# A change to a kernel

A Trainium2 kernel in raw Bass for eight cores. Each change is traced through the code before it is run; then its result is given, and at the end why.

## The inputs

From the reference program:

~~~python
kernel_name = 'mk_seq_preln_d1_jaxref_1024_1d2050'
def setup_inputs(seed: int = 0):
    np.random.seed(seed)
    _w = jnp.asarray
    def _L0_attn_setup():
        import jax, jax.numpy as jnp
        import numpy as np
        import math
        from functools import partial
        N_HEAD = 16
        CHUNK = 64
        key = jax.random.key(seed)
        ks = jax.random.split(key, 5)
        B, T, D = (4, 4096, 1024)
        s = 0.02
        return {'x': jax.random.normal(ks[0], (B, T, D), jnp.float32), 'Wq': jax.random.normal(ks[1], (D, D), jnp.float32) * s, 'Wk': jax.random.normal(ks[2], (D, D), jnp.float32) * s, 'Wv': jax.random.normal(ks[3], (D, D), jnp.float32) * s, 'Wo': jax.random.normal(ks[4], (D, D), jnp.float32) * s, 'alpha_raw': jnp.zeros((1, N_HEAD, 1, 1), jnp.float32), 'beta_raw': jnp.zeros((1, N_HEAD, 1, 1), jnp.float32)}
    _L0_attn_in = _L0_attn_setup()
    def _L0_ffn_setup():
        import jax, jax.numpy as jnp
        import numpy as np
        DM, NE, ES, ESZ = (1024, 16, 4, 64)
        BATCH, SEQ = (8, 2048)
        key = jax.random.key(seed)
        k = jax.random.split(key, 5)
        scale = 0.02
        return {'x': jax.random.normal(k[0], (BATCH, SEQ, DM), dtype=jnp.float32), 'controller': jax.random.normal(k[1], (DM, NE, ES), dtype=jnp.float32) * scale, 'f1': jax.random.normal(k[2], (DM, NE, ES, ESZ), dtype=jnp.float32) * scale, 'f2': jax.random.normal(k[3], (NE, ES, ESZ, DM), dtype=jnp.float32) * scale, 'bias': jax.random.normal(k[4], (NE, ES, ESZ), dtype=jnp.float32) * scale}
    _L0_ffn_in = _L0_ffn_setup()
    _d = {
        "L0_attn_x": _L0_attn_in["x"],
        "L0_attn_Wq": _L0_attn_in["Wq"],
        "L0_attn_Wk": _L0_attn_in["Wk"],
        "L0_attn_Wv": _L0_attn_in["Wv"],
        "L0_attn_Wo": _L0_attn_in["Wo"],
        "L0_attn_alpha_raw": _L0_attn_in["alpha_raw"],
        "L0_attn_beta_raw": _L0_attn_in["beta_raw"],
        "L0_ffn_controller": _L0_ffn_in["controller"],
        "L0_ffn_f1": _L0_ffn_in["f1"],
        "L0_ffn_f2": _L0_ffn_in["f2"],
        "L0_ffn_bias": _L0_ffn_in["bias"],
    }
    _x0 = _d["L0_attn_x"]
    _d["L0_attn_x"] = jax.random.normal(jax.random.fold_in(jax.random.key(seed), 1), (16, 2048, 1024), dtype=_x0.dtype)
    del _x0
    return _d
~~~

## The kernel

This version passes the check below. Parts that the changes do not touch are left out, as marked.

~~~python
import numpy as np
from contextlib import ExitStack
import concourse.bass as bass
import concourse.mybir as mybir
from concourse.bass_utils import run_bass_kernel_spmd
F32 = mybir.dt.float32
BF16 = mybir.dt.bfloat16
AF = mybir.ActivationFunctionType
ALU = mybir.AluOpType
AX = mybir.AxisListType.X
NCORE = 8
TC = 4096
D = 1024
NH = 16
NT = 32
NCONST = 16 * 15
PREP = 13
NY = 6
NR = 9
class Signal:
    def __init__(self, sem):
        self.sem = sem
        self.n = 0
    def on(self, ins, by=1):
        ins.then_inc(self.sem, by)
        self.n += by
        return self.n
def hrow(h):
    return (h % 2) * 8 + h // 2
def build_nc():
    nc = bass.Bass("TRN2", target_bir_lowering=False)
    ap = {}
    def din(name, shape):
        ap[name] = nc.dram_tensor(name, shape, F32, kind="ExternalInput").ap()
        return ap[name]
# ... lines 36 to 40 left out
    ctrl_h = din("ctrl", [D, 64])
    f1_h = din("f1w", [4096, D])
    f2_h = din("f2w", [4096, D])
    bias_h = din("bias", [128, 32])
    araw_h = din("araw", [128, 8])
    braw_h = din("braw", [128, 8])
    ident_h = din("ident", [128, 128])
    maskj_h = din("maskj", [64, 64])
    masklo_h = din("masklo", [64, 64])
# ... lines 50 to 52 left out
    out_h = nc.dram_tensor("out", [TC, D], F32, kind="ExternalOutput").ap()
    x1_d = nc.dram_tensor("x1d", [TC, D], BF16, kind="Internal").ap()
    f1_d = nc.dram_tensor("f1d", [4096, D], BF16, kind="Internal").ap()
    f2_d = nc.dram_tensor("f2d", [4096, D], BF16, kind="Internal").ap()
    with ExitStack() as ctx:
        def sb(stack, name, shape, dt=BF16):
            return stack.enter_context(nc.sbuf_tensor(name, shape, dt))
        def ps(stack, name, shape, dt=F32):
            return stack.enter_context(nc.psum_tensor(name, shape, dt))
        def sem(name):
            return ctx.enter_context(nc.semaphore(name))
        ident_bf = sb(ctx, "ident_bf", [128, 128])
        ones1 = sb(ctx, "ones1", [1, 128], F32)
        cst = sb(ctx, "cst", [128, 4], F32)
        tie_sb = sb(ctx, "tie_sb", [1, 128], F32)
        ctrl_sb = sb(ctx, "ctrl_sb", [128, 512])
        bias_sb = sb(ctx, "bias_sb", [128, 32], F32)
        gmask_sb = sb(ctx, "gmask_sb", [128, 8])
        phase_a(nc, ctx, sb, ps, sem, locals())
        phase_b(nc, ctx, sb, ps, sem, locals())
    return nc
def phase_a(nc, ctx, sb, ps, sem, env):
    x_h, x1_d = env["x_h"], env["x1_d"]
    wq_h, wk_h, wv_h, wo_h = env["wq_h"], env["wk_h"], env["wv_h"], env["wo_h"]
    ident_bf, cst, ones1 = env["ident_bf"], env["cst"], env["ones1"]
    tie_sb, ctrl_sb, bias_sb, gmask_sb = env["tie_sb"], env["ctrl_sb"], env["bias_sb"], env["gmask_sb"]
    f1_d, f2_d, f1_h, f2_h = env["f1_d"], env["f2_d"], env["f1_h"], env["f2_h"]
    s_const = sem("s_const")
    s_wk = sem("s_wk")
    s_wv = sem("s_wv")
    s_wq = sem("s_wq")
    s_wo = sem("s_wo")
    s_x = [sem(f"s_xin{b}") for b in range(3)]
    s_xr = [sem(f"s_xres{b}") for b in range(2)]
    s_x1st = [sem(f"s_x1st{b}") for b in range(2)]
    s_cast = sem("s_cast")
    s_prep = sem("s_prep")
    s_esig = sem("s_esig")
    s_stat = sem("s_stat")
    s_ln = sem("s_ln")
# ... lines 93 to 112 left out
    s_pa = sem("s_pa")
    s_a = sem("s_a")
    s_ai = sem("s_ai")
    s_pb = sem("s_pb")
# ... lines 117 to 128 left out
    s_ptm = sem("s_ptm")
    s_pden = sem("s_pden")
    s_lden = sem("s_lden")
    s_rec = sem("s_rec")
    s_pn = sem("s_pn")
# ... lines 134 to 138 left out
    with ExitStack() as pa:
# ... lines 140 to 145 left out
        mj = sb(pa, "mj", [128, 64])
        eye2 = sb(pa, "eye2", [128, 64])
        onesblk = sb(pa, "onesblk", [128, 128])
        ab_sb = sb(pa, "ab_sb", [128, 16], F32)
        nega = sb(pa, "nega", [128, 8], F32)
        b01 = sb(pa, "b01", [128, 8], F32)
        x_sb = [sb(pa, f"x{b}", [128, 1024], F32) for b in range(3)]
        xr_sb = [sb(pa, f"xr{b}", [128, 1024], F32) for b in range(2)]
# ... lines 154 to 168 left out
        A = [sb(pa, f"A{k}", [128, 1024]) for k in range(5)]
        AI = [sb(pa, f"AI{k}", [128, 1024]) for k in range(6)]
        B = [sb(pa, f"B{k}", [128, 1024]) for k in range(5)]
        W = [sb(pa, f"W{k}", [128, 1024]) for k in range(2)]
        Wf = sb(pa, "Wf", [128, 1024])
        RHS = sb(pa, "RHS", [128, 1024])
# ... lines 175 to 177 left out
        PT = sb(pa, "PT", [128, 1024])
        rden = sb(pa, "rden", [128, 1024], F32)
        Pn = sb(pa, "Pn", [128, 1024])
        o_fm = sb(pa, "o_fm", [128, 1024])
# ... lines 182 to 185 left out
        psW = ps(pa, "psW", [128, 1024])
        psY = ps(pa, "psY", [128, 1024])
        psT = psD0[:, :].bitcast(BF16)
        def heads(ap):
            return ap.rearrange("p (h c) -> p h c", c=64)
        def by_mask(m):
            return m[:, :].unsqueeze(1).broadcast_to([128, 16, 64])
        def home(h, s, k):
            return s if h % 2 == 0 or k % 2 == 0 else 1 - s
        def sync(y):
            def load_x(t):
                y.dma_start(out=x_sb[t % 3][0:64, :], in_=x_h[t * 64:t * 64 + 64, :]).then_inc(s_x[t % 3], 16)
                y.dma_start(out=x_sb[t % 3][64:128, :],
                            in_=x_h[2048 + t * 64:2048 + t * 64 + 64, :]).then_inc(s_x[t % 3], 16)
            def load_xr(t):
                y.dma_start(out=xr_sb[t % 2][0:64, :], in_=x_h[t * 64:t * 64 + 64, :]).then_inc(s_xr[t % 2], 16)
                y.dma_start(out=xr_sb[t % 2][64:128, :],
                            in_=x_h[2048 + t * 64:2048 + t * 64 + 64, :]).then_inc(s_xr[t % 2], 16)
            def store_x1(t):
                y.wait_ge(s_x1, 2 * t + 2)
                y.dma_start(out=x1_d[t * 128:t * 128 + 128, :], in_=x1_sb[t % 2][:]).then_inc(s_x1st[t % 2], 16)
            load_x(0)
            load_x(1)
            load_x(2)
            load_xr(0)
            load_xr(1)
            for i in range(-2, NT + 3):
                if i + 5 < NT:
                    y.wait_ge(s_xn, i + 3)
                    load_x(i + 5)
                if 0 <= i - 3 < NT:
                    store_x1(i - 3)
                    if i - 1 < NT:
                        load_xr(i - 1)
            y.wait_ge(s_x1st[0], 16 * (NT // 2))
            y.wait_ge(s_x1st[1], 16 * (NT // 2))
        def pool(g):
            g.dma_start(out=ident_bf[:], in_=env["ident_h"]).then_inc(s_const, 16)
            for w_sb, w_h, s_land in ((wk_sb, wk_h, s_wk),):
                g.dma_start(out=w_sb[:, :].rearrange("p (c n) -> p c n", c=8),
                            in_=w_h.rearrange("(c p) n -> p c n", p=128)).then_inc(s_land, 16)
            g.dma_start(out=ab_sb[:, 0:8], in_=env["araw_h"]).then_inc(s_const, 16)
            g.dma_start(out=ab_sb[:, 8:16], in_=env["braw_h"]).then_inc(s_const, 16)
            for m_sb, m_h in ((mj, env["maskj_h"]), (mlo, env["masklo_h"]), (mup, env["maskup_h"]),
                              (eye2, env["ident_h"][0:64, 0:64])):
                g.dma_start(out=m_sb[0:64, :], in_=m_h).then_inc(s_const, 16)
                g.dma_start(out=m_sb[64:128, :], in_=m_h).then_inc(s_const, 16)
            g.dma_start(out=tie_sb[:], in_=env["tie_h"]).then_inc(s_const, 16)
            g.dma_start(out=ctrl_sb[:, :].rearrange("p (c n) -> p c n", c=8),
                        in_=env["ctrl_h"].rearrange("(c p) n -> p c n", p=128)).then_inc(s_const, 16)
            g.dma_start(out=bias_sb[:], in_=env["bias_h"]).then_inc(s_const, 16)
            g.dma_start(out=gmask_sb[:], in_=env["gmask_h"]).then_inc(s_const, 16)
            for w_sb, w_h, s_land in ((wv_sb, wv_h, s_wv), (wq_sb, wq_h, s_wq), (wo_sb, wo_h, s_wo)):
                g.dma_start(out=w_sb[:, :].rearrange("p (c n) -> p c n", c=8),
                            in_=w_h.rearrange("(c p) n -> p c n", p=128)).then_inc(s_land, 16)
            g.wait_ge(s_const, NCONST)
            g.wait_ge(s_prep, PREP)
            for i in range(0, NT + 3):
                u, e = i - 2, i - 3
                if i < 32:
                    c_h, c_d, r = (f1_h, f1_d, i // 2 * 256) if i % 2 == 0 else (f2_h, f2_d, i // 2 * 256)
                    g.dma_start(out=c_d[r:r + 256, :], in_=c_h[r:r + 256, :]).then_inc(s_cast, 16)
                if i < NT:
                    g.wait_ge(s_kraw, 2 * i + 2)
                    g.tensor_tensor(sq_sb[:], kraw[:], kraw[:], ALU.mult).then_inc(s_sq, 1)
                if 0 <= e < NT - 1:
                    g.wait_ge(s_m, e + 1)
                    g.tensor_tensor(Ms_sb[:, :].rearrange("p (s a c) -> p s a c", s=2, a=8),
                                    M_sb[:, :].rearrange("p (s a c) -> p s a c", s=2, a=8),
                                    b01[:, :].unsqueeze(1).unsqueeze(3).broadcast_to([128, 2, 8, 64]),
                                    ALU.mult).then_inc(s_ms, 1)
                if 0 <= u < NT:
                    g.wait_ge(s_exp, u + 1)
                    g.tensor_tensor(heads(PT[:, :]), heads(PT[:, :]), by_mask(mj), ALU.mult).then_inc(s_ptm, 1)
                if i < NT:
                    g.wait_ge(s_kss, i + 1)
                    g.tensor_scalar_max(kss[:], kss[:], 1e-24).then_inc(s_kmax, 1)
                    g.wait_ge(s_rk, 2 * i + 2)
                    g.tensor_tensor(heads(k_tm[i % 3][:, :]), heads(kraw[:, :]),
                                    rk[:, :].unsqueeze(2).broadcast_to([128, 16, 64]), ALU.mult).then_inc(s_ktm, 1)
                if 0 <= i - 1 < NT:
                    g.wait_ge(s_g, i)
                    g.tensor_tensor(heads(A[0][:, :]), heads(g_sb[:, :]), by_mask(mlo), ALU.mult).then_inc(s_mask, 1)
                if 0 <= u < NT:
                    g.wait_ge(s_rec, u + 1)
                    g.tensor_tensor(Pn[:], PT[:], rden[:], ALU.mult).then_inc(s_pn, 1)
                if 0 <= i - 1 < NT:
                    g.tensor_tensor(heads(B[0][:, :]), heads(g_sb[:, :]), by_mask(mup), ALU.mult).then_inc(s_mask, 1)
                if i < NT:
                    g.wait_ge(s_kfm, i + 1)
                    g.tensor_tensor(ka_fm[i % 3][:, :].rearrange("p (a t) -> p a t", a=8),
                                    k_fm[i % 3][:, :].rearrange("p (a t) -> p a t", a=8),
                                    nega[:, :].unsqueeze(2).broadcast_to([128, 8, 128]), ALU.mult).then_inc(s_ka, 1)
            g.wait_ge(s_cast, 16 * 32)
        def act(s):
            def ln_steps(t):
                s.wait_ge(s_stat, 3 * t + 3)
                s.activation(rstd[:, 0:1], mv[:, 1:2], AF.Ln, bias=cst[:, 0:1]).then_inc(s_ln, 1)
                s.wait_ge(s_ln, 2 * t + 1)
                s.activation(rstd[:, 1:2], rstd[:, 0:1], AF.Exp, scale=-0.5).then_inc(s_ln, 1)
            def power_a(u, k):
                s.wait_ge(s_pa, 5 * u + k)
                s.copy(A[k][:], psX[:, 0:1024]).then_inc(s_a, 1)
            def power_b(u, k):
                s.wait_ge(s_pb, 4 * u + k)
                s.copy(B[k][:], psX[:, 0:1024]).then_inc(s_b, 1)
            def k_half(i, hf):
                s.wait_ge(s_pk, 2 * i + hf + 1)
                s.copy(kraw[:, hf * 512:hf * 512 + 512], (psD0, psD1)[hf][:, :]).then_inc(s_kraw, 1)
            def v_half(i, hf):
                s.wait_ge(s_pv, 2 * i + hf + 1)
                s.copy(v_tm[i % 3][:, hf * 512:hf * 512 + 512], (psD0, psD1)[hf][:, :]).then_inc(s_v, 1)
            def q_half(i, hf):
                s.wait_ge(s_pq, 2 * i + hf + 1)
                s.copy(q_fm[i % 3][:, hf * 512:hf * 512 + 512], (psD0, psD1)[hf][:, :]).then_inc(s_q, 1)
            s.wait_ge(s_const, NCONST)
            s.activation(ab_sb[:, :], ab_sb[:, :], AF.Exp, scale=-1.0).then_inc(s_esig, 1)
            s.wait_ge(s_prep, PREP)
            ln_steps(0)
            for i in range(-1, NT + 3):
                u = i - 2
                proj = 0 <= i < NT
                solve = 0 <= u < NT
                if proj:
                    k_half(i, 0)
                if solve:
                    power_a(u, 1)
                if proj:
                    k_half(i, 1)
                if solve:
                    power_b(u, 1)
                if proj:
                    v_half(i, 0)
                if solve:
                    power_a(u, 2)
                    power_b(u, 2)
                if proj:
                    v_half(i, 1)
                if solve:
                    power_a(u, 3)
                    s.wait_ge(s_psc, u + 1)
                    s.activation(PT[:], psY[:, 0:1024], AF.Exp, scale=0.125).then_inc(s_exp, 1)
                if proj:
                    s.wait_ge(s_kmax, i + 1)
                    s.activation(rk[:], kss[:], AF.Ln).then_inc(s_rk, 1)
                    s.wait_ge(s_rk, 2 * i + 1)
                    s.activation(rk[:], rk[:], AF.Exp, scale=-0.5).then_inc(s_rk, 1)
                    q_half(i, 0)
                if solve:
                    power_b(u, 3)
                if i + 2 < NT:
                    ln_steps(i + 2)
                if proj:
                    q_half(i, 1)
                if 0 <= i - 1 < NT:
                    s.wait_ge(s_pg, i)
                    s.copy(g_sb[:], psX[:, 0:1024]).then_inc(s_g, 1)
                if solve:
                    s.wait_ge(s_pden, u + 1)
                    s.activation(rden[:], psY[:, 0:1024], AF.Ln).then_inc(s_lden, 1)
                    s.wait_ge(s_lden, u + 1)
                    s.activation(rden[:], rden[:], AF.Exp, scale=-1.0).then_inc(s_rec, 1)
                    power_a(u, 4)
                    power_b(u, 4)
                    s.wait_ge(s_po, u + 1)
                    s.copy(o_fm[:, :].rearrange("p (a s c) -> p s a c", a=8, s=2),
                           psY[:, 0:1024].rearrange("p (s a c) -> p s a c", s=2, a=8)).then_inc(s_o, 1)
        def pe(t):
            def k_half(i, hf):
                if hf == 0:
                    t.wait_ge(s_xfm, i + 1)
                    if i > 0:
                        t.wait_ge(s_kfm, i)
                else:
                    if i > 0:
                        t.wait_ge(s_q, 2 * i)
# ... lines 362 to 368 left out
            def v_part(i, hf, lo, hi):
                if lo == 0:
                    t.wait_ge(s_kraw, 2 * i + hf + 1)
                for kc in range(lo, hi):
                    ins = t.matmul((psD0, psD1)[hf][:, :], xn_fm[i % 2][:, kc * 128:(kc + 1) * 128],
                                   wv_sb[:, kc * 1024 + hf * 512:kc * 1024 + hf * 512 + 512],
                                   start=(kc == 0), stop=(kc == 7))
                if hi == 8:
                    ins.then_inc(s_pv, 1)
            def x_turn(i):
                t.wait_ge(s_xn, i + 1)
                if i > 0:
                    t.wait_ge(s_v, 2 * i - 1)
                for kc in range(8):
                    ins = t.transpose(psT[:, kc * 128:(kc + 1) * 128], xn_tm[:, kc * 128:(kc + 1) * 128], ident_bf[:])
                ins.then_inc(s_tx, 1)
            def q_half(i, hf):
                if hf == 1:
                    t.wait_ge(s_v, 2 * i + 2)
                elif i + 1 < NT:
                    t.wait_ge(s_xfm, i + 2)
                else:
                    t.wait_ge(s_v, 2 * i + 1)
                for oc in range(4 * hf, 4 * hf + 4):
                    for kc in range(8):
                        ins = t.matmul((psD0, psD1)[hf][:, (oc % 4) * 128:(oc % 4) * 128 + 128],
                                       wq_sb[:, kc * 1024 + oc * 128:kc * 1024 + oc * 128 + 128],
                                       xn_fm[i % 2][:, kc * 128:(kc + 1) * 128],
                                       start=(kc == 0), stop=(kc == 7))
                ins.then_inc(s_pq, 1)
            def k_turn(i):
                t.wait_ge(s_ktm, i + 1)
                t.wait_ge(s_q, 2 * i + 1)
                if i > 2:
                    t.wait_ge(s_x1, 2 * (i - 3) + 1)
                for oc in range(8):
                    ins = t.transpose(psT[:, oc * 128:(oc + 1) * 128], k_tm[i % 3][:, oc * 128:(oc + 1) * 128],
                                      ident_bf[:])
                ins.then_inc(s_tk, 1)
            def wo_part(e, hf, lo, hi):
                if lo == 0:
                    t.wait_ge(s_o, e + 1)
                    if e + 3 < NT:
                        t.wait_ge(s_q, 2 * (e + 3) + hf + 1)
                    else:
                        t.wait_ge(s_kfm, NT)
                        t.wait_ge(s_x1, 2 * e)
# ... lines 416 to 419 left out
                if hi == 8:
                    ins.then_inc(s_pwo, 1)
            def gram(j):
                t.wait_ge(s_ka, j + 1)
                if j > 0:
                    t.wait_ge(s_b, 4 * (j - 1) + 3)
                for h in range(NH):
                    r, hr = (h % 2) * 64, hrow(h)
                    for s in range(2):
                        c = (h // 2) * 128 + s * 64
                        ins = t.matmul(psX[s * 64:s * 64 + 64, hr * 64:hr * 64 + 64],
                                       ka_fm[j % 3][r:r + 64, c:c + 64], k_fm[j % 3][r:r + 64, c:c + 64],
                                       start=True, stop=True, tile_position=(r, s * 64))
                ins.then_inc(s_pg, 1)
            def power(u, k, left, right, width, s_done):
                for h in range(NH):
                    hr = hrow(h)
                    for s in range(2):
                        r, c = home(h, s, k) * 64, home(h, s, k + 1) * 64
                        ins = t.matmul(psX[c:c + 64, hr * 64:hr * 64 + width],
                                       left[k][r:r + 64, hr * 64:hr * 64 + 64],
                                       right[k][r:r + 64, hr * 64:hr * 64 + width],
                                       start=True, stop=True, tile_position=(r, c))
                ins.then_inc(s_done, 1)
            def power_a(u, k):
                if k == 1:
                    t.wait_ge(s_mask, 2 * u + 2)
                    if u > 0:
                        t.wait_ge(s_ai, 6 * u)
                else:
                    t.wait_ge(s_b, 4 * u + k - 1)
                if k == 4 and u + 1 < NT:
                    t.wait_ge(s_g, u + 2)
                power(u, k - 1, B, A, 32 if k == 5 else 64, s_pa)
            def power_b(u, k):
                t.wait_ge(s_a, 4 * u + k)
                power(u, k - 1, A, B, 64, s_pb)
            def factor(u, k):
                if 6 * u + k > 0:
                    t.wait_ge(s_w, 6 * u + k)
                t.wait_ge(s_ai, 6 * u + k + 1)
                for h in range(NH):
                    hr = hrow(h)
                    for s in range(2):
                        r, c = home(h, s, k) * 64, home(h, s, k + 1) * 64
                        w_old = (k_tm[u % 3][r:r + 64, h * 64:h * 64 + 64] if k == 0
                                 else W[(k + 1) % 2][r:r + 64, hr * 64:hr * 64 + 64])
                        ins = t.matmul(psW[c:c + 64, hr * 64:hr * 64 + 64], AI[k][r:r + 64, hr * 64:hr * 64 + 64], w_old,
                                       start=True, stop=True, tile_position=(r, c))
                ins.then_inc(s_pw, 1)
            def state_h(e):
# ... lines 471 to 473 left out
                for h in range(NH):
                    p, hr = (h % 2) * 64, hrow(h)
                    for s in range(2):
                        c = s * 512 + (h // 2) * 64
                        ins = t.matmul(psY[p:p + 64, c:c + 64], Wf[s * 64:s * 64 + 64, hr * 64:hr * 64 + 64],
                                       RHS[s * 64:s * 64 + 64, hr * 64:hr * 64 + 64],
                                       start=True, stop=True, tile_position=(s * 64, p))
                ins.then_inc(s_ph, 1)
            def state_m(e):
                t.wait_ge(s_h, e + 1)
                for h in range(NH):
                    p, hr = (h % 2) * 64, hrow(h)
                    for s in range(2):
                        c = s * 512 + (h // 2) * 64
                        ins = t.matmul(psY[p:p + 64, c:c + 64], RHS[s * 64:s * 64 + 64, hr * 64:hr * 64 + 64],
                                       Wf[s * 64:s * 64 + 64, hr * 64:hr * 64 + 64],
                                       start=True, stop=True, tile_position=(s * 64, p))
                ins.then_inc(s_pm, 1)
            def k_by_h(u):
# ... lines 493 to 496 left out
                for h in range(NH):
                    r, hr = (h % 2) * 64, hrow(h)
                    for s in range(2):
                        c = (h // 2) * 128 + s * 64
                        sc = s * 512 + (h // 2) * 64
                        ins = t.matmul(psY[s * 64:s * 64 + 64, hr * 64:hr * 64 + 64], ka_fm[u % 3][r:r + 64, c:c + 64],
                                       H_sb[r:r + 64, sc:sc + 64],
                                       start=True, stop=True, tile_position=(r, s * 64))
                ins.then_inc(s_pkh, 1)
            def scores(u):
                t.wait_ge(s_rhs, u + 1)
                t.wait_ge(s_q, 2 * u + 2)
                for h in range(NH):
                    r, hr = (h % 2) * 64, hrow(h)
                    for s in range(2):
                        c = (h // 2) * 128 + s * 64
                        ins = t.matmul(psY[s * 64:s * 64 + 64, hr * 64:hr * 64 + 64], k_fm[u % 3][r:r + 64, c:c + 64],
                                       q_fm[u % 3][r:r + 64, c:c + 64],
                                       start=True, stop=True, tile_position=(r, s * 64))
                ins.then_inc(s_psc, 1)
            def row_sums(u):
                t.wait_ge(s_ptm, u + 1)
                for hf in range(2):
                    ins = t.matmul(psY[:, hf * 512:hf * 512 + 512], onesblk[:], PT[:, hf * 512:hf * 512 + 512],
                                   start=True, stop=True)
                ins.then_inc(s_pden, 1)
            def o_value(u, s, h):
                p, hr = (h % 2) * 64, hrow(h)
                c = s * 512 + (h // 2) * 64
                return t.matmul(psY[p:p + 64, c:c + 64], v_tm[u % 3][s * 64:s * 64 + 64, h * 64:h * 64 + 64],
                                Pn[s * 64:s * 64 + 64, hr * 64:hr * 64 + 64],
                                start=False, stop=True, tile_position=(s * 64, p), skip_group_check=True)
            def queries(u):
                t.wait_ge(s_lden, u + 1)
                if u > 0:
                    t.wait_ge(s_ms, u)
                for s in range(2):
                    for h in range(NH):
                        p = (h % 2) * 64
                        c = s * 512 + (h // 2) * 64
                        qc = (h // 2) * 128 + s * 64
                        ins = t.matmul(psY[p:p + 64, c:c + 64], Ms_sb[p:p + 64, c:c + 64],
                                       q_fm[u % 3][p:p + 64, qc:qc + 64],
                                       start=(h < 2), stop=False, tile_position=(p, p), skip_group_check=True)
                ins.then_inc(s_pqm, 1)
            def values(u):
                t.wait_ge(s_pn, u + 1)
                t.wait_ge(s_pqm, u + 1)
                for h in range(NH):
                    o_value(u, 0, h)
                    ins = o_value(u, 1, h)
                ins.then_inc(s_po, 1)
            for i in range(-1, NT + 3):
                u, e = i - 2, i - 3
                proj = 0 <= i < NT
                solve = 0 <= u < NT
                ends = 0 <= e < NT
                if i == 0:
                    t.wait_ge(s_wk, 16)
                if proj:
                    k_half(i, 0)
                if solve:
                    power_a(u, 1)
                if ends:
                    factor(e, 5)
                if proj:
                    k_half(i, 1)
                if solve:
                    power_b(u, 1)
                    factor(u, 0)
# ... lines 567 to 570 left out
                if proj:
                    v_part(i, 0, 0, 8)
                if solve:
                    power_a(u, 2)
                    factor(u, 1)
# ... lines 576 to 579 left out
                if i + 1 < NT:
                    x_turn(i + 1)
                if solve:
                    power_b(u, 2)
                    k_by_h(u)
                if proj:
                    v_part(i, 1, 4, 8)
                if solve:
                    power_a(u, 3)
                    factor(u, 2)
                    scores(u)
                if i == 0:
                    t.wait_ge(s_wq, 16)
                if proj:
                    q_half(i, 0)
                if solve:
                    power_b(u, 3)
                if proj:
                    q_half(i, 1)
                if 0 <= i - 1 < NT:
                    gram(i - 1)
                if solve:
                    factor(u, 3)
                    row_sums(u)
                if i == 3:
                    t.wait_ge(s_wo, 16)
                if ends:
                    wo_part(e, 0, 0, 8)
                if solve:
                    power_a(u, 4)
                if ends:
                    wo_part(e, 1, 0, 4)
                if proj:
                    k_turn(i)
                if solve:
                    power_b(u, 4)
                    queries(u)
                if ends:
                    wo_part(e, 1, 4, 8)
                if solve:
                    power_a(u, 5)
                    factor(u, 4)
                    values(u)
        def dve(v):
            def stats(t):
                xt = x_sb[t % 3]
                v.wait_ge(s_x[t % 3], 32 * (t // 3 + 1))
                if t > 0:
                    v.wait_ge(s_ln, 2 * t)
                v.bn_stats(bst[:, 0:6], xt[:, 0:512]).then_inc(s_stat, 1)
                v.bn_stats(bst[:, 6:12], xt[:, 512:1024]).then_inc(s_stat, 1)
                v.wait_ge(s_stat, 3 * t + 2)
                v.bn_aggr(mv[:, 0:2], bst[:, 0:12]).then_inc(s_stat, 1)
            def normal(t):
                v.wait_ge(s_ln, 2 * t + 2)
                if t > 0:
                    v.wait_ge(s_tx, t)
                v.tensor_scalar(xn_tm[:], x_sb[t % 3][:], mv[:, 0:1], rstd[:, 1:2],
                                ALU.subtract, ALU.mult).then_inc(s_xn, 1)
            def plus_eye(u, k):
                if k == 0:
                    v.wait_ge(s_mask, 2 * u + 1)
                else:
                    v.wait_ge(s_a, 4 * u + k)
                v.tensor_tensor(heads(AI[k][:, :]), heads(A[k][:, :]), by_mask(eye2), ALU.add).then_inc(s_ai, 1)
            def factor(u, k):
                v.wait_ge(s_pw, 6 * u + k + 1)
                v.tensor_copy((Wf if k == 5 else W[k % 2])[:], psW[:, 0:1024]).then_inc(s_w, 1)
            def x1_half(e, hf):
                if hf == 0:
                    v.wait_ge(s_xr[e % 2], 32 * (e // 2 + 1))
                    if e > 1:
                        v.wait_ge(s_x1st[e % 2], 16 * (e // 2))
                v.wait_ge(s_pwo, 2 * e + hf + 1)
                v.tensor_add(x1_sb[e % 2][:, hf * 512:hf * 512 + 512], xr_sb[e % 2][:, hf * 512:hf * 512 + 512],
                             (psD0, psD1)[hf][:, :]).then_inc(s_x1, 1)
            prep = Signal(s_prep)
            prep.on(v.memset(ones1[:], 1.0))
            prep.on(v.memset(cst[:, 0:1], 1e-5))
            prep.on(v.memset(onesblk[:], 0.0))
            prep.on(v.memset(H_sb[:], 0.0))
            prep.on(v.memset(M_sb[:], 0.0))
            zero = prep.on(v.memset(Ms_sb[:], 0.0))
            v.wait_ge(s_prep, zero)
            prep.on(v.memset(onesblk[0:64, 0:64], 1.0))
            prep.on(v.memset(onesblk[64:128, 64:128], 1.0))
            v.wait_ge(s_esig, 1)
            plus = prep.on(v.tensor_scalar_add(ab_sb[:, :], ab_sb[:, :], 1.0))
            v.wait_ge(s_prep, plus)
            sig = prep.on(v.reciprocal(ab_sb[:, :], ab_sb[:, :]))
            v.wait_ge(s_prep, sig)
            prep.on(v.tensor_scalar_mul(nega[:], ab_sb[:, 0:8], -0.5))
            prep.on(v.tensor_scalar_mul(b01[:], ab_sb[:, 8:16], 0.2))
            v.wait_ge(s_const, NCONST)
            prep.on(v.tensor_copy(heads(AI[5][:, :]), by_mask(eye2)))
            assert prep.n == PREP
            stats(0)
            normal(0)
            for i in range(-1, NT + 3):
                u, e = i - 2, i - 3
                proj = 0 <= i < NT
                solve = 0 <= u < NT
                ends = 0 <= e < NT
                if ends:
                    factor(e, 5)
                if solve:
                    plus_eye(u, 0)
                    plus_eye(u, 1)
                    factor(u, 0)
                if ends:
                    v.wait_ge(s_ph, e + 1)
                    v.tensor_add(H_sb[:], H_sb[:], psY[:, 0:1024]).then_inc(s_h, 1)
                if solve:
                    factor(u, 1)
                if ends:
                    v.wait_ge(s_pm, e + 1)
                    if e > 0:
                        v.wait_ge(s_ms, e)
                    v.tensor_add(M_sb[:], M_sb[:], psY[:, 0:1024]).then_inc(s_m, 1)
                if i + 1 < NT:
                    v.wait_ge(s_tx, i + 2)
                    v.tensor_copy(xn_fm[(i + 1) % 2][:], psT).then_inc(s_xfm, 1)
                if solve:
                    v.wait_ge(s_pkh, u + 1)
                    v.tensor_add(RHS[:, :].rearrange("p (b a c) -> p b a c", b=2, a=8),
                                 v_tm[u % 3][:, :].rearrange("p (a b c) -> p b a c", a=8, b=2),
                                 psY[:, 0:1024].rearrange("p (b a c) -> p b a c", b=2, a=8)).then_inc(s_rhs, 1)
                    plus_eye(u, 2)
                if i + 2 < NT:
                    stats(i + 2)
                if solve:
                    factor(u, 2)
                if proj:
                    v.wait_ge(s_sq, i + 1)
                    v.reduce_sum(kss[:, :].unsqueeze(2), heads(sq_sb[:, :]), axis=AX).then_inc(s_kss, 1)
                if solve:
                    plus_eye(u, 3)
                    factor(u, 3)
                if i + 2 < NT:
                    normal(i + 2)
                if ends:
                    x1_half(e, 0)
                if solve:
                    plus_eye(u, 4)
                if proj:
                    v.wait_ge(s_tk, i + 1)
                    v.tensor_copy(k_fm[i % 3][:], psT).then_inc(s_kfm, 1)
                if ends:
                    x1_half(e, 1)
                if solve:
                    v.wait_ge(s_pa, 5 * u + 5)
                    v.tensor_tensor(heads(AI[5][:, :])[:, :, 0:32], heads(psX[:, 0:1024])[:, :, 0:32],
                                    eye2[:, 0:32].unsqueeze(1).broadcast_to([128, 16, 32]), ALU.add).then_inc(s_ai, 1)
                    factor(u, 4)
        with nc.Block() as block:
# ... lines 735 to 739 left out
def phase_b(nc, ctx, sb, ps, sem, env):
    x1_d, out_h = env["x1_d"], env["out_h"]
    f1_d, f2_d = env["f1_d"], env["f2_d"]
    ident_bf, ones1, cst = env["ident_bf"], env["ones1"], env["cst"]
    tie_sb, ctrl_sb, bias_sb, gmask_sb = env["tie_sb"], env["ctrl_sb"], env["bias_sb"], env["gmask_sb"]
    s_x = [sem(f"b_x{b}") for b in range(NY)]
    s_stat = sem("b_stat")
# ... lines 747 to 774 left out
    with ExitStack() as pb:
        R = sb(pb, "R", [128, 65536])
# ... lines 777 to 788 left out
        P = [ps(pb, f"P{b}", [128, 1024]) for b in range(4)]
# ... lines 790 to 802 left out
        def place(e):
            return R6[:, e // 16, :, :, e % 16, :]
        def blocks(ap):
            return ap[:, 0:1024].rearrange("p (c l g) -> p c l g", c=8, l=16)
        def chosen(ap):
            return ap.rearrange("p (k r) -> p k r", k=4)
        def gather_place(n, c):
            return R6[:, :, c, n % 16, :, :].rearrange("p k e g -> p k (e g)")
        def w1(m):
            return ring[:, (m % NR) * 2048:(m % NR) * 2048 + 1024]
        def w2(m):
            return ring[:, (m % NR) * 2048 + 1024:(m % NR) * 2048 + 2048]
        def out_ps(m, j):
            return P[(2 * m + j) % 3]
        def sync(y):
            def load_y(n):
                if n >= NY:
                    y.wait_ge(s_pg, 8 * (n - NY + 1))
                y.dma_start(out=y_sb[n % NY][:], in_=x1_d[n * 128:n * 128 + 128, :]).then_inc(s_x[n % NY], 16)
            def load_pair(m):
                p = m % 32
                if m >= NR:
                    y.wait_ge(s_pf2, 2 * (m - NR + 1))
                y.dma_start(out=w1(m), in_=f1_d[p * 128:p * 128 + 128, :]).then_inc(s_w[m % NR], 16)
                y.dma_start(out=w2(m), in_=f2_d[p * 128:p * 128 + 128, :]).then_inc(s_w[m % NR], 16)
            def load_xs(n):
                if n % 16 >= 3:
                    y.wait_ge(s_outf, n - 2)
                y.dma_start(out=xs_sb[n % 3], in_=x1_d[n * 128:n * 128 + 128, :]).then_inc(s_xs[n % 3], 16)
            def store(n):
                y.wait_ge(s_outf, n + 1)
                y.dma_start(out=out_h[n * 64:n * 64 + 64, :], in_=outf_sb[n % 2][0:64, :]).then_inc(s_out[n % 2], 16)
                y.dma_start(out=out_h[2048 + n * 64:2048 + n * 64 + 64, :],
                            in_=outf_sb[n % 2][64:128, :]).then_inc(s_out[n % 2], 16)
# ... lines 837 to 857 left out
        def pool(g):
            def select(n):
                g.wait_ge(s_permT, n + 1)
                if n > 1:
                    g.wait_ge(s_pg, 8 * (n - 1))
                    g.wait_ge(s_tps, n - 1)
                g.tensor_tensor(psel_sb[n % 2][:, :].rearrange("p (e g) -> p e g", g=8),
                                permT_sb[:, :].unsqueeze(2).broadcast_to([128, 64, 8]),
                                gmask_sb[:, :].unsqueeze(1).broadcast_to([128, 64, 8]),
                                ALU.mult).then_inc(s_psel, 1)
            for half in range(2):
                for j in range(16):
                    select(16 * half + j)
        def act(s):
            def ln_steps(n):
                b = n % 2
                s.wait_ge(s_stat, 3 * n + 3)
                if n > 1:
                    s.wait_ge(s_y, n - 1)
                s.activation(rstd[b][:, 0:1], mv[b][:, 1:2], AF.Ln, bias=cst[:, 0:1]).then_inc(s_ln, 1)
                s.wait_ge(s_ln, 2 * n + 1)
                s.activation(rstd[b][:, 1:2], rstd[b][:, 0:1], AF.Exp, scale=-0.5).then_inc(s_ln, 1)
            def gathered(n, c):
                s.wait_ge(s_pg, 8 * n + c + 1)
                s.copy(gather_place(n, c), chosen(gath[c % 4])).then_inc(s_ga, 1)
            def relu(m):
                s.wait_ge(s_pf1, m + 1)
                if m > 1:
                    s.wait_ge(s_pf2, 2 * (m - 1))
                s.activation(inner_sb[m % 2][:], psF[m % 2], AF.Relu,
                             bias=bias_sb[:, m % 32:m % 32 + 1]).then_inc(s_relu, 1)
            for half in range(2):
                ln_steps(16 * half)
                ln_steps(16 * half + 1)
                if half > 0:
                    s.wait_ge(s_pt, 64 * half)
                for j in range(-2, 17):
                    if 0 <= j - 1 < 16:
                        for c in range(3):
                            gathered(16 * half + j - 1, c)
                    if j + 4 < 16:
                        ln_steps(16 * half + j + 4)
                    if 0 <= j - 1 < 16:
                        for c in range(3, 7):
                            gathered(16 * half + j - 1, c)
                relu(32 * half)
                for p in range(32):
                    m = 32 * half + p
                    if p + 1 < 32:
                        relu(m + 1)
                    s.wait_ge(s_pf2, 2 * m + 2)
                    s.copy(place(2 * p + 1), blocks(out_ps(m, 1))).then_inc(s_ia, 1)
                for tl in range(16):
                    n = 16 * half + tl
                    for k in (1, 3):
                        s.wait_ge(s_pt, 4 * n + k + 1)
                        s.copy(rows_sb[k], rows_ps[k]).then_inc(s_sa, 1)
        def pe(t):
            def y_turn(n):
                t.wait_ge(s_y, n + 1)
                if n > 0:
                    t.wait_ge(s_yf, n)
                for c in range(8):
                    ins = t.transpose(psYT[:, c * 128:(c + 1) * 128], y_sb[n % NY][:, c * 128:(c + 1) * 128], ident_bf[:])
                ins.then_inc(s_ty, 1)
            def logits(n):
                t.wait_ge(s_yf, n + 1)
                if n > 0:
                    t.wait_ge(s_perm, n)
                for c in range(8):
                    t.matmul(psL, ctrl_sb[:, c * 64:(c + 1) * 64], yf_sb[n % 2][:, c * 128:(c + 1) * 128],
                             start=(c == 0), stop=False)
                t.matmul(psL, ones1[:, 0:64], tie_sb[:, 0:128], start=False, stop=True).then_inc(s_log, 1)
            def perm_turn(n):
                t.wait_ge(s_perm, n + 1)
                if n > 0:
                    t.wait_ge(s_permT, n)
                t.transpose(psPT, perm_sb[:], ident_bf[0:64, 0:64]).then_inc(s_tp, 1)
            def psel_turn(n):
                if n > 0:
                    t.wait_ge(s_pselT, n)
                for k in range(4):
                    ins = t.transpose(psST[:, k * 128:(k + 1) * 128], psel_sb[n % 2][:, k * 128:(k + 1) * 128],
                                      ident_bf[:])
                ins.then_inc(s_tps, 1)
            def gather(n, c):
                if c > 3:
                    t.wait_ge(s_ga, 7 * n + c - 3)
                elif n > 0 and c < 3:
                    t.wait_ge(s_ga, 7 * (n - 1) + c + 5)
                elif n > 0:
                    t.wait_ge(s_gv, n)
                t.matmul(gath[c % 4], y_sb[n % NY][:, c * 128:(c + 1) * 128], psel_sb[n % 2][:],
                         start=True, stop=True).then_inc(s_pg, 1)
            def layer1(m):
                t.wait_ge(s_w[m % NR], 32 * (m // NR + 1))
                if m > 1:
                    t.wait_ge(s_relu, m - 1)
                for c in range(8):
                    for j in range(2):
                        ins = t.matmul(psF[m % 2][j * 64:j * 64 + 64, :],
                                       w1(m)[:, c * 128 + j * 64:c * 128 + j * 64 + 64],
                                       place(2 * (m % 32) + j)[:, c, :, :],
                                       start=(c == 0), stop=(c == 7), tile_position=(0, j * 64))
                ins.then_inc(s_pf1, 1)
# ... lines 963 to 976 left out
            def rows(n, k):
                if n % 16 > 0:
                    if k % 2 == 0:
                        t.wait_ge(s_sv, 2 * (n - 1) + k // 2 + 1)
                    else:
                        t.wait_ge(s_sa, 2 * (n - 1) + k // 2 + 1)
                for c in range(8):
                    ins = t.transpose(rows_ps[k][:, c * 128:(c + 1) * 128],
                                      R6[:, k, c, n % 16, :, :].rearrange("p e g -> p (e g)"), ident_bf[:])
                ins.then_inc(s_pt, 1)
            def scatter(n, k):
                if k % 2 == 0:
                    t.wait_ge(s_sv, 2 * n + k // 2 + 1)
                else:
                    t.wait_ge(s_sa, 2 * n + k // 2 + 1)
                if k == 0 and n > 1:
# ... lines 993 to 1041 left out
        def dve(v):
            def stats(n):
                v.wait_ge(s_x[n % NY], 16 * (n // NY + 1))
                if n > 0:
                    v.wait_ge(s_stat, 3 * n)
                if n > 1:
                    v.wait_ge(s_ln, 2 * n - 2)
                v.bn_stats(bst[:, 0:6], y_sb[n % NY][:, 0:512]).then_inc(s_stat, 1)
                v.bn_stats(bst[:, 6:12], y_sb[n % NY][:, 512:1024]).then_inc(s_stat, 1)
                v.wait_ge(s_stat, 3 * n + 2)
                v.bn_aggr(mv[n % 2][:, 0:2], bst[:, 0:12]).then_inc(s_stat, 1)
            def norm(n):
                v.wait_ge(s_ln, 2 * n + 2)
                v.tensor_scalar(y_sb[n % NY][:], y_sb[n % NY][:], mv[n % 2][:, 0:1], rstd[n % 2][:, 1:2],
                                ALU.subtract, ALU.mult).then_inc(s_y, 1)
            def add_x1(n):
                v.wait_ge(s_psc, n + 1)
                v.wait_ge(s_xs[n % 3], 16 * (n // 3 + 1))
                if n > 1:
                    v.wait_ge(s_out[n % 2], 32 * (n // 2))
                v.tensor_add(outf_sb[n % 2], xs_sb[n % 3], P[n % 2][:, 0:1024]).then_inc(s_outf, 1)
# ... lines 1063 to 1116 left out
def _consts():
    ident = np.eye(128, dtype=np.float32)
    maskj = np.triu(np.ones((64, 64), np.float32))
    masklo = np.tril(np.ones((64, 64), np.float32), -1)
    maskup = np.triu(np.ones((64, 64), np.float32), 1)
    tie = np.tile(np.linspace(0.0, 1e-6, 16, dtype=np.float32), 8)[None, :]
    gmask = (np.arange(128)[:, None] // 16 == np.arange(8)[None, :]).astype(np.float32)
    return ident, maskj, masklo, maskup, tie, gmask
def _by_parity(raw):
    r = np.asarray(raw, np.float32).reshape(8, 2)
    return np.ascontiguousarray(np.repeat(r.T, 64, axis=0))
# ... lines 1128 to 1157 left out
~~~

## The check

Each version is built for the chip and then run in the instruction-level simulator with its race detector on. The run must end, and the outputs must be finite and agree with the reference within bounds. A version can fail by a data race, a semaphore race, a deadlock, NaN or inf, wrong values, a read of memory that it has not written, or a refusal by the build. The simulator fills memory that was never written with NaN and refuses most reads of bytes that still belong to an earlier tile.

## Change 1, to the kernel above

~~~diff
--- before.py
+++ after.py
@@ -13,7 +13,7 @@
 D = 1024
 NH = 16
 NT = 32
-NCONST = 16 * 15
+NCONST = 16 * 14
 PREP = 13
 NY = 6
 NR = 9
@@ -77,6 +77,7 @@
     ident_bf, cst, ones1 = env["ident_bf"], env["cst"], env["ones1"]
     tie_sb, ctrl_sb, bias_sb, gmask_sb = env["tie_sb"], env["ctrl_sb"], env["bias_sb"], env["gmask_sb"]
     f1_d, f2_d, f1_h, f2_h = env["f1_d"], env["f2_d"], env["f1_h"], env["f2_h"]
+    s_ident = sem("s_ident")
     s_const = sem("s_const")
     s_wk = sem("s_wk")
     s_wv = sem("s_wv")
@@ -207,20 +208,19 @@
             load_x(0)
             load_x(1)
             load_x(2)
-            load_xr(0)
-            load_xr(1)
             for i in range(-2, NT + 3):
+                if 0 <= i - 2 < NT:
+                    y.wait_ge(s_a, 4 * (i - 2) + 2)
+                    load_xr(i - 2)
                 if i + 5 < NT:
                     y.wait_ge(s_xn, i + 3)
                     load_x(i + 5)
                 if 0 <= i - 3 < NT:
                     store_x1(i - 3)
-                    if i - 1 < NT:
-                        load_xr(i - 1)
             y.wait_ge(s_x1st[0], 16 * (NT // 2))
             y.wait_ge(s_x1st[1], 16 * (NT // 2))
         def pool(g):
-            g.dma_start(out=ident_bf[:], in_=env["ident_h"]).then_inc(s_const, 16)
+            g.dma_start(out=ident_bf[:], in_=env["ident_h"]).then_inc(s_ident, 16)
             for w_sb, w_h, s_land in ((wk_sb, wk_h, s_wk),):
                 g.dma_start(out=w_sb[:, :].rearrange("p (c n) -> p c n", c=8),
                             in_=w_h.rearrange("(c p) n -> p c n", p=128)).then_inc(s_land, 16)
@@ -242,9 +242,6 @@
             g.wait_ge(s_prep, PREP)
             for i in range(0, NT + 3):
                 u, e = i - 2, i - 3
-                if i < 32:
-                    c_h, c_d, r = (f1_h, f1_d, i // 2 * 256) if i % 2 == 0 else (f2_h, f2_d, i // 2 * 256)
-                    g.dma_start(out=c_d[r:r + 256, :], in_=c_h[r:r + 256, :]).then_inc(s_cast, 16)
                 if i < NT:
                     g.wait_ge(s_kraw, 2 * i + 2)
                     g.tensor_tensor(sq_sb[:], kraw[:], kraw[:], ALU.mult).then_inc(s_sq, 1)
@@ -257,6 +254,8 @@
                 if 0 <= u < NT:
                     g.wait_ge(s_exp, u + 1)
                     g.tensor_tensor(heads(PT[:, :]), heads(PT[:, :]), by_mask(mj), ALU.mult).then_inc(s_ptm, 1)
+                    g.dma_start(out=f1_d[u * 128:u * 128 + 128, :],
+                                in_=f1_h[u * 128:u * 128 + 128, :]).then_inc(s_cast, 16)
                 if i < NT:
                     g.wait_ge(s_kss, i + 1)
                     g.tensor_scalar_max(kss[:], kss[:], 1e-24).then_inc(s_kmax, 1)
@@ -269,6 +268,8 @@
                 if 0 <= u < NT:
                     g.wait_ge(s_rec, u + 1)
                     g.tensor_tensor(Pn[:], PT[:], rden[:], ALU.mult).then_inc(s_pn, 1)
+                    g.dma_start(out=f2_d[u * 128:u * 128 + 128, :],
+                                in_=f2_h[u * 128:u * 128 + 128, :]).then_inc(s_cast, 16)
                 if 0 <= i - 1 < NT:
                     g.tensor_tensor(heads(B[0][:, :]), heads(g_sb[:, :]), by_mask(mup), ALU.mult).then_inc(s_mask, 1)
                 if i < NT:
@@ -276,7 +277,7 @@
                     g.tensor_tensor(ka_fm[i % 3][:, :].rearrange("p (a t) -> p a t", a=8),
                                     k_fm[i % 3][:, :].rearrange("p (a t) -> p a t", a=8),
                                     nega[:, :].unsqueeze(2).broadcast_to([128, 8, 128]), ALU.mult).then_inc(s_ka, 1)
-            g.wait_ge(s_cast, 16 * 32)
+            g.wait_ge(s_cast, 16 * 64)
         def act(s):
             def ln_steps(t):
                 s.wait_ge(s_stat, 3 * t + 3)
@@ -298,9 +299,7 @@
             def q_half(i, hf):
                 s.wait_ge(s_pq, 2 * i + hf + 1)
                 s.copy(q_fm[i % 3][:, hf * 512:hf * 512 + 512], (psD0, psD1)[hf][:, :]).then_inc(s_q, 1)
-            s.wait_ge(s_const, NCONST)
-            s.activation(ab_sb[:, :], ab_sb[:, :], AF.Exp, scale=-1.0).then_inc(s_esig, 1)
-            s.wait_ge(s_prep, PREP)
+            s.wait_ge(s_prep, 2)
             ln_steps(0)
             for i in range(-1, NT + 3):
                 u = i - 2
@@ -335,14 +334,18 @@
                     power_b(u, 3)
                 if i + 2 < NT:
                     ln_steps(i + 2)
+                if i == -1:
+                    s.wait_ge(s_const, NCONST)
+                    s.activation(ab_sb[:, :], ab_sb[:, :], AF.Exp, scale=-1.0).then_inc(s_esig, 1)
                 if proj:
                     q_half(i, 1)
+                if solve:
+                    s.wait_ge(s_pden, u + 1)
+                    s.activation(rden[:], psY[:, 0:1024], AF.Ln).then_inc(s_lden, 1)
                 if 0 <= i - 1 < NT:
                     s.wait_ge(s_pg, i)
                     s.copy(g_sb[:], psX[:, 0:1024]).then_inc(s_g, 1)
                 if solve:
-                    s.wait_ge(s_pden, u + 1)
-                    s.activation(rden[:], psY[:, 0:1024], AF.Ln).then_inc(s_lden, 1)
                     s.wait_ge(s_lden, u + 1)
                     s.activation(rden[:], rden[:], AF.Exp, scale=-1.0).then_inc(s_rec, 1)
                     power_a(u, 4)
@@ -546,6 +549,7 @@
                     o_value(u, 0, h)
                     ins = o_value(u, 1, h)
                 ins.then_inc(s_po, 1)
+            t.wait_ge(s_ident, 16)
             for i in range(-1, NT + 3):
                 u, e = i - 2, i - 3
                 proj = 0 <= i < NT
@@ -596,11 +600,11 @@
                     power_b(u, 3)
                 if proj:
                     q_half(i, 1)
+                if solve:
+                    factor(u, 3)
+                    row_sums(u)
                 if 0 <= i - 1 < NT:
                     gram(i - 1)
-                if solve:
-                    factor(u, 3)
-                    row_sums(u)
                 if i == 3:
                     t.wait_ge(s_wo, 16)
                 if ends:
@@ -656,6 +660,8 @@
             prep = Signal(s_prep)
             prep.on(v.memset(ones1[:], 1.0))
             prep.on(v.memset(cst[:, 0:1], 1e-5))
+            stats(0)
+            normal(0)
             prep.on(v.memset(onesblk[:], 0.0))
             prep.on(v.memset(H_sb[:], 0.0))
             prep.on(v.memset(M_sb[:], 0.0))
@@ -663,18 +669,6 @@
             v.wait_ge(s_prep, zero)
             prep.on(v.memset(onesblk[0:64, 0:64], 1.0))
             prep.on(v.memset(onesblk[64:128, 64:128], 1.0))
-            v.wait_ge(s_esig, 1)
-            plus = prep.on(v.tensor_scalar_add(ab_sb[:, :], ab_sb[:, :], 1.0))
-            v.wait_ge(s_prep, plus)
-            sig = prep.on(v.reciprocal(ab_sb[:, :], ab_sb[:, :]))
-            v.wait_ge(s_prep, sig)
-            prep.on(v.tensor_scalar_mul(nega[:], ab_sb[:, 0:8], -0.5))
-            prep.on(v.tensor_scalar_mul(b01[:], ab_sb[:, 8:16], 0.2))
-            v.wait_ge(s_const, NCONST)
-            prep.on(v.tensor_copy(heads(AI[5][:, :]), by_mask(eye2)))
-            assert prep.n == PREP
-            stats(0)
-            normal(0)
             for i in range(-1, NT + 3):
                 u, e = i - 2, i - 3
                 proj = 0 <= i < NT
@@ -696,6 +690,8 @@
                     if e > 0:
                         v.wait_ge(s_ms, e)
                     v.tensor_add(M_sb[:], M_sb[:], psY[:, 0:1024]).then_inc(s_m, 1)
+                if solve:
+                    plus_eye(u, 2)
                 if i + 1 < NT:
                     v.wait_ge(s_tx, i + 2)
                     v.tensor_copy(xn_fm[(i + 1) % 2][:], psT).then_inc(s_xfm, 1)
@@ -704,7 +700,6 @@
                     v.tensor_add(RHS[:, :].rearrange("p (b a c) -> p b a c", b=2, a=8),
                                  v_tm[u % 3][:, :].rearrange("p (a b c) -> p b a c", a=8, b=2),
                                  psY[:, 0:1024].rearrange("p (b a c) -> p b a c", b=2, a=8)).then_inc(s_rhs, 1)
-                    plus_eye(u, 2)
                 if i + 2 < NT:
                     stats(i + 2)
                 if solve:
@@ -717,6 +712,17 @@
                     factor(u, 3)
                 if i + 2 < NT:
                     normal(i + 2)
+                if i == -1:
+                    v.wait_ge(s_esig, 1)
+                    plus = prep.on(v.tensor_scalar_add(ab_sb[:, :], ab_sb[:, :], 1.0))
+                    v.wait_ge(s_prep, plus)
+                    sig = prep.on(v.reciprocal(ab_sb[:, :], ab_sb[:, :]))
+                    v.wait_ge(s_prep, sig)
+                    prep.on(v.tensor_scalar_mul(nega[:], ab_sb[:, 0:8], -0.5))
+                    prep.on(v.tensor_scalar_mul(b01[:], ab_sb[:, 8:16], 0.2))
+                    v.wait_ge(s_const, NCONST)
+                    prep.on(v.tensor_copy(heads(AI[5][:, :]), by_mask(eye2)))
+                    assert prep.n == PREP
                 if ends:
                     x1_half(e, 0)
                 if solve:
~~~

### Trace

1. The diff in order.
 - NCONST goes from 16*15 to 16*14, and a semaphore `s_ident` takes the identity load.
 - Sync: `load_xr` moves to iteration t+2 behind `s_a`; buffers `xr_sb[2]`.
 - Pool: 32 casts of 256 rows become 64 of 128 rows, and the last wait is 16*64.
 - Act: the start wait becomes `s_prep` 2. The `ab_sb` Exp moves to i == -1. `Ln` of `rden` (psY) goes before the `g_sb` copy (psX).
 - PE: a wait on `s_ident` is added. `factor(u, 3)` and `row_sums(u)` go before `gram(i - 1)`.
 - DVE: `stats(0)`/`normal(0)` go after two memsets. The `ab_sb` chain moves to i == -1. `plus_eye(u, 2)` goes before the `xn_fm` copy.

2. Constants. What remains on `s_const` is araw and braw 2, four masks at two loads each 8, and tie, ctrl, bias, gmask 4. That is 14 loads, so 224 = NCONST. The printed readers of `ident_bf` in phase A are PE transposes, and `t.wait_ge(s_ident, 16)` stands ahead of the PE loop. Phase B runs after phase A's block; the code of that block is left out.

3. Startup. Can act run on unwritten data after only `s_prep` 2? The first two increments come from `ones1` and `cst[:, 0:1]`, both on DVE, a FIFO queue whose signals fire on completion. `ln_steps(0)` reads `mv` (s_stat 3) and `cst`, both covered. DVE `normal(0)` waits `s_ln` 2, which act supplies without `s_const`, so there is no cycle.

4. Trip i = -1. DVE waits `s_tx` 1. PE `x_turn(0)` needs `s_ident` 16 and `s_xn` 1, both available. DVE copies `xn_fm[0]`, runs `stats(1)` (s_ln 2 met), then `normal(1)` needs `s_ln` 4. Act runs `ln_steps(1)` first, then waits `s_const` and issues the `ab_sb` Exp. DVE then passes `s_esig` 1. Act depends on nothing of DVE beyond `s_stat` 6. The prep signals are 6 memsets, 2 onesblk blocks, plus, sig, nega, b01 and AI[5], which makes 13, so the assert holds. Each dependent step waits: `v.wait_ge(s_prep, plus)` and `v.wait_ge(s_prep, sig)`. Pool still waits `PREP` before reading `nega` and `b01`, and its first loop work needs `s_kraw` 2, so DVE's i = -1 trip does not depend on it.

5. Other consumers of the moved prep. Act no longer waits 13; its printed reads are `cst`, `ab_sb`, PSUM and its own chain, none of the later prep outputs. `eye2` is first read on DVE by `AI[5]`, after DVE's own `s_const` wait; `plus_eye(0, 0)` comes at i = 2. `onesblk` is read in `row_sums(0)` behind `s_ptm` 1, which comes from pool after `PREP`. `Ms_sb` is read in `queries(0)`, later on PE than `row_sums(0)`, so the same chain covers it. `H_sb` is read in `k_by_h(0)`, whose waits are left out. PE has by then passed `factor(0, 0)`'s `s_ai` and `power_a`'s `s_mask`, the latter from pool after `PREP`. The memset is ordered.

6. `load_xr`. Slot t%2 was last read by `x1_half(t-2)`. Sync iteration t+2 comes after iteration t+1, where `store_x1(t - 2)` waits `s_x1` 2(t-2)+2, both halves read. For t = 0, 1 the slots are fresh. For t = 31, i = 33 lies within range(-2, 35). `x1_half(e, 0)` waits `s_xr[e % 2]` at 32(e//2+1); the next load on that semaphore is issued only after this use, so no mixed increments can satisfy it.

7. Does the new `s_a` wait starve sync? At i = 10 it waits 34, which is `power_a(8, 2)` in act iteration 10. DVE at i = 10 needs x tile 12 for `stats`, loaded in sync iteration 7, and xr tile 7, loaded in sync iteration 9 behind `s_a` 30. All of these come from earlier trips. `s_x1st` for e = 7 needs `store_x1(5)` of sync iteration 8. No circle arises.

8. Casts. u = 0..31 with 128 rows covers 4096 rows of both `f1_d` and `f2_d`. 64 DMAs times 16 is 1024, matching the final wait. Sharing one semaphore among DMAs in flight is the hazard the Trainium skill describes under DMA semaphores, yet only the full total is awaited. The cast from F32 to BF16 stays on GpSimd, as that page requires.

9. PE reorder at a middle trip, i = 10, u = 8. `factor(8, 3)` needs `s_w` 51 (DVE `factor(8, 2)`) and `s_ai` 52 (`plus_eye(8, 3)`, behind `s_a` 35). Between them DVE waits `s_sq` 11, from pool's first step after `s_kraw` 22. None needs `gram(9)`. `row_sums(8)` needs `s_ptm` 9, from pool after `s_exp` 9 and `s_m` 8, again earlier. `gram(9)` then needs `s_ka` 10, from pool's previous trip, and `s_b` 35, from act `power_b(8, 3)`. Act goes `q_half`, `Ln` on `s_pden` 9, copy on `s_pg` 10, the same order as PE. `power_a(8, 4)` waits `s_g` 10, issued before act waits for it.

10. Hazards from that reorder. Is `rden` overwritten while pool's `Pn(7)` reads it? `s_pden` 9 follows `s_ptm` 9, which pool issues after `Pn(7)`; Pool instructions do not act as a barrier between cores, but each core handles its own partitions and the semaphore fires when all eight are done. `g_sb` was last read by pool's masks in trip 9, before that trip's `s_ka` 10, which `gram(9)` awaits. The bank rule concerns one bank touched by two engines: `Ln` reads psY while `gram` writes psX, which are separate tensors of two banks each. `queries` returns to psY only after `s_lden`.

11. Reordered consumers in pool: `A[0]` waits `s_g`, then `Pn` waits `s_rec`. Act supplies `s_g` before the Exp, so pool is not reversed. At i = 1 no solve exists and gram(0) runs alone; at i = 33 gram is absent and `k == 4 and u + 1 < NT` is false.

12. `plus_eye(u, 2)` earlier. It waits `s_a` 4u+2. Act needs `v_half(i, 0)`, fed by `v_part(i, 0, 0, 8)`, and `s_pa` 5u+2. PE issues that before `x_turn(i + 1)`, so the DVE copy it now delays is not a prerequisite. Lines 567-570 before it are left out; DVE's `H_sb` add and `factor(u, 1)` still precede the new wait. AI[2]'s old reader, `factor(u-1, 2)`, was awaited through `s_pw`. The order of `s_ai` increments stays 0, 1, 2, 3, 4, 5.

13. Weighing. No fault appears in the printed lines. The riskiest new access is the later `load_xr` overwrite, closed by `y.wait_ge(s_x1, 2 * t + 2)` in the preceding trip's store; next comes `Ln` into `rden`, closed by `t.wait_ge(s_ptm, u + 1)`. The forecast is a pass.

Verdict before the run: it passes the check (chance of passing: 90 in 100).

### Result

The version passed the check. It also gave the right result on a Trainium2 chip.

## Why change 1 passed

A near version deadlocked:

~~~text
DeadlockException: Deadlock detected!
simulate(): machine quiescent with 5 timeline(s) still parked — deadlock:
  Core 0: DVE waits for ACT, ACT waits for DVE.
  Core 0: DVE is stuck at I-30911 (EventSemaphore, just before kernel.py:641): s_ln (Sem117) is 2 and must be >= 4. ACT I-942 (Activation, kernel.py:284) would add 1, but comes 2 instructions after I-940, where ACT is stuck; 61 more instructions would add to it.
  Core 0: ACT is stuck at I-940 (EventSemaphore, just before kernel.py:284): s_prep (Sem114) is 8 and must be >= 13. DVE I-30915 (TensorScalarPtr, kernel.py:717) would add 1, but comes 4 instructions after I-30911, where DVE is stuck; 4 more instructions would add to it.
[cut]
~~~

From that version to this one:

~~~diff
--- before.py
+++ after.py
@@ -302,7 +302,4 @@
             s.wait_ge(s_prep, 2)
             ln_steps(0)
-            s.wait_ge(s_const, NCONST)
-            s.activation(ab_sb[:, :], ab_sb[:, :], AF.Exp, scale=-1.0).then_inc(s_esig, 1)
-            s.wait_ge(s_prep, PREP)
             for i in range(-1, NT + 3):
                 u = i - 2
@@ -338,4 +335,7 @@
                 if i + 2 < NT:
                     ln_steps(i + 2)
+                if i == -1:
+                    s.wait_ge(s_const, NCONST)
+                    s.activation(ab_sb[:, :], ab_sb[:, :], AF.Exp, scale=-1.0).then_inc(s_esig, 1)
                 if proj:
                     q_half(i, 1)
~~~

The riskiest place is the start, where the ScalarE and VectorE queues feed each other. On VectorE the last five `prep` increments now come after `normal(1)` in trip i = -1, and `normal(1)` waits `s_ln` 2*1+2 = 4. ScalarE must therefore issue `ln_steps(1)` without needing `s_prep` above 8. It does: it opens with `s.wait_ge(s_prep, 2)`, runs `ln_steps(0)`, and in trip -1 runs `ln_steps(i + 2)` before the `ab_sb` Exp, with no wait on `PREP` left. VectorE then gets `s_ln` 4, later `s_esig` 1, and finishes the prep.

The near version kept `s.wait_ge(s_prep, PREP)` after `ln_steps(0)`, ahead of the loop. Its message shows exactly that circle: ACT parked with `s_prep` at 8 needing 13, DVE parked with `s_ln` at 2 needing 4, each missing increment behind the other's wait. The eight are six memsets and the two `onesblk` blocks. In the original kernel the wait was harmless, because VectorE did all 13 before `stats(0)`.

The rule comes from the code and the message: a queue runs in order, so an increment behind a blocked wait never arrives. The Trainium skill supports it by calling these queues strict FIFO. The chip result was also right.

The trace in hindsight. Step 4 decided it: ScalarE runs `ln_steps(1)` before its `s_const` wait and needs of VectorE only `s_stat` 6 there; step 5 adds that the `PREP` wait is gone and that no printed ScalarE read needed it. Recounted: 14 constant loads give 224; prep 6 + 2 + 5 = 13; 64 casts give 1024; at i = 10 the values `s_a` 34 and 30, `s_w` 51, `s_ai` 52, `s_b` 35 hold. Step 5's list of ScalarE's printed reads is incomplete: it omits `mv` and `kss`, which are guarded by `s_stat` and `s_kmax` and are not prep outputs, so its conclusion stands. Step 2 left phase A's block unseen, step 5 the waits of `k_by_h`, step 12 the omitted PE lines, and step 10's two banks for psX rest on a declaration left out. The pass settles those doubts for the simulator's run, and the chip gave the right result.

To carry over. When set-up work on one engine moves behind its first loop trip, compare every other engine's start wait on that set-up's total with the increments still issued ahead of the moved point, and follow what the first trip needs back from that engine.
